# A change to a kernel

A Trainium2 kernel in raw Bass. Each change is traced through the code before it is run; then its result is given, and at the end why.

## The inputs

From the reference program:

~~~python
kernel_name = 'mk_gnn_ffn_d1_gnn_r32_b0f516'
~~~

The reference program's inputs, by name, type and shape:

~~~text
x: float32 [3125, 256]
src: int32 [53125]
dst: int32 [53125]
L0_gnn_Wq: float32 [256, 256]
L0_gnn_bq: float32 [256]
L0_gnn_Wk: float32 [256, 256]
L0_gnn_bk: float32 [256]
L0_gnn_Wv: float32 [256, 256]
L0_gnn_bv: float32 [256]
L0_gnn_Wskip: float32 [256, 256]
L0_gnn_bskip: float32 [256]
L0_gnn_ln1_g: float32 [256]
L0_gnn_ln1_b: float32 [256]
L0_gnn_W1: float32 [256, 1024]
L0_gnn_b1: float32 [1024]
L0_gnn_W2: float32 [1024, 256]
L0_gnn_b2: float32 [256]
L0_gnn_ln2_g: float32 [256]
L0_gnn_ln2_b: float32 [256]
L0_ffn_Wr: float32 [256, 8]
L0_ffn_br: float32 [8]
L0_ffn_W1: float32 [8, 256, 256]
L0_ffn_b1: float32 [8, 256]
L0_ffn_g1: float32 [8, 256]
L0_ffn_be1: float32 [8, 256]
L0_ffn_m1: float32 [8, 256]
L0_ffn_v1: float32 [8, 256]
L0_ffn_W2: float32 [8, 256, 256]
L0_ffn_b2: float32 [8, 256]
L0_ffn_g2: float32 [8, 256]
L0_ffn_be2: float32 [8, 256]
L0_ffn_m2: float32 [8, 256]
L0_ffn_v2: float32 [8, 256]
L0_ffn_Wo: float32 [8, 256, 256]
L0_ffn_bo: float32 [8, 256]
~~~

## The kernel

This version passes the check below. Parts that the changes do not touch are left out, as marked.

~~~python
from contextlib import ExitStack
import concourse.bass as bass
from concourse import mybir
F32 = mybir.dt.float32
BF16 = mybir.dt.bfloat16
F32R = mybir.dt.float32r
I32 = mybir.dt.int32
ALU = mybir.AluOpType
ACT = mybir.ActivationFunctionType
AX = mybir.AxisListType
P = 128
N, HID, E = 3125, 256, 53125
H, D = 4, 64
FF = 4 * HID
NB, BP = 25, 128
# ... lines 16 to 18 left out
KC = HID // P
LT = 2
# ... lines 21 to 23 left out
STEPS = TILES + NB - 1
CP = 8
C = STEPS // CP
SG, SP_ = 2, STEPS // 2
W = LT * CP
CR = 4
RING = CR * CP
R = H * W
# ... lines 32 to 36 left out
PV_LAG = CP + 6
SUM_LAG = CP + 8
ADD_LAG = SUM_LAG + 1
LATE = STEPS - SUM_LAG + 1
NQ, NA, NO = 4, 2, 4
FC = FF // P
CW = 4 * BP
CH = [3, 4, 4, 4, 4, 3, 3]
NC = len(CH)
NPT = NC * FC
S_LAG = 2
NE = 8
XP = [(0, 1), (1, 4), (4, 12), (12, 20), (20, NB)]
EV = TP // 16 * 16
PARTS = [(0, REST // 16 * 16), (REST // 16 * 16, REST)]
RC = -(-REST // 8) * 8
# ... lines 53 to 58 stand in the diff
LATE_R = {2: NC - 2, 5: NC - 1}
NBA = NB - CH[-1] - CH[-2]
BIAS = NC + 2
LG_AT = [g + 2 * (g >= NC - 2) for g in range(NC)]
LG_DONE = (NC, NC + 4)
LN_EPS = 1e-5
BN_EPS = 1e-3
SCALE = float(D) ** -0.5
def held(eng, turn):
    eng.sem_inc(turn, 1)
def project(nc, ctx, io, keep):
    c = ExitStack()
    with c:
        def sb(name, shape, dt=F32):
            return c.enter_context(nc.sbuf_tensor(name, shape, dt))
        def pb(name, shape):
            return c.enter_context(nc.psum_tensor(name, shape, F32))
        def sem(name):
            return ctx.enter_context(nc.semaphore(name))
# ... lines 78 to 97 left out
        before = sb("before", [TP, TG, NB])
# ... lines 99 to 116 left out
        psKV = [pb(f"psKV{b}", [P, 512]) for b in range(3)]
        psT = [pb(f"psT{b}", [P, 512]) for b in range(2)]
        psX = [pb(f"psX{b}", [P, 512]) for b in range(3)]
# ... lines 120 to 125 left out
        s_st, s_mv, s_ve, s_rs = sem("s_st"), sem("s_mv"), sem("s_ve"), sem("s_rs")
# ... lines 127 to 132 left out
        ident, iotaF, iotaP, one = keep["ident"], keep["iotaF"], keep["iotaP"], keep["one"]
        ones = keep["ones"]
        acc, wqs, bqs, onesr = keep["acc"], keep["wqs"], keep["bqs"], keep["onesr"]
# ... lines 136 to 151 left out
        def _(sp):
# ... lines 153 to 159 left out
            def store(t):
                sp.wait_ge(s_row, t + 1)
                sp.dma_start(kv_v[:, t, :], kvst[:, t % KVB, :]).then_inc(s_kvo[t % KVB], 16)
# ... lines 163 to 167 left out
            def word_before(p0, p1):
                with nc.allow_non_contiguous_dma(reason="one word per pair of edge tiles"):
# ... lines 170 to 182 left out
            for t in range(NB):
                store(t)
# ... lines 185 to 191 left out
        def _(pool):
# ... lines 193 to 205 left out
            def roots(k):
                a, b = SGRP[k]
                pool.wait_ge(s_mv, b)
# ... lines 209 to 214 left out
            nc.gpsimd.memset(acc[:, :, HID:HALFW], 0.0)
# ... lines 216 to 232 left out
        def _(act):
# ... lines 234 to 237 left out
            def part(t):
                act.wait_ge(s_tr, t + 1)
                nc.scalar.activation(acc[:, t, 0:HID], psT[t % 2][:, 0:HID], ACT.Copy).then_inc(s_xt, 1)
            for t in range(NB):
                part(t)
                if t == 3:
                    act.dma_start(wqs[:, :, 0:HID], io["L0_gnn_Wq"].rearrange("(k p) n -> p k n", p=P)).then_inc(s_wqs, 16)
                    act.dma_start(wqs[:, :, HID:2 * HID], io["L0_gnn_Wskip"].rearrange("(k p) n -> p k n", p=P)).then_inc(s_wqs, 16)
# ... lines 246 to 251 left out
                if t == AT_PLACES:
                    act.wait_ge(s_tabpe, 3)
                    nc.scalar.activation(by_step(keep["srcI"][:, :]), as_made(psX[0], P), ACT.Copy).then_inc(s_srcI, 1)
                    nc.scalar.activation(by_step(keep["startN"][:, :]), as_made(psX[2], P), ACT.Copy).then_inc(s_srcI, 1)
                if AT_ENDS < t <= AT_ENDS + H:
# ... lines 257 to 260 left out
                    for l in range(LT):
                        nc.scalar.activation(keep["fwd"][:, :, h, 1 + l:W + 1:LT],
                                             psX[2][0:1, l * STEPS:(l + 1) * STEPS].rearrange("p (c j) -> p c j", c=C), ACT.Copy)
        @block.tensor
        def _(pe):
# ... lines 266 to 272 left out
            def products(t):
# ... lines 274 to 276 left out
                for k in range(KC):
                    last = nc.tensor.matmul(psKV[t % 3][:, :], acc[:, t, k * P:(k + 1) * P], wkv[:, k, :],
# ... lines 279 to 319 left out
        def _(dve):
# ... lines 321 to 328 left out
            def aggregate(t):
                dve.wait_ge(s_st, t + 1)
                nc.vector.bn_aggr(mv[:, t, :], st[:, t, :]).then_inc(s_mv, 1)
# ... lines 332 to 335 left out
            def norm(t):
# ... lines 337 to 341 left out
                nc.vector.tensor_scalar(xn[:, t % 4, :], xs[:, t, :], mv[:, t, 0:1], rs[:, t:t + 1],
                                        ALU.subtract, ALU.mult).then_inc(s_xn, 1)
# ... lines 344 to 377 left out
            def tiles():
# ... lines 379 to 382 left out
                nc.vector.tensor_tensor(tidx[:, :], ioGf[:, :], bs[:, :], ALU.subtract).then_inc(s_tile, 1)
                nc.vector.tensor_scalar(bm[:, :], bs[:, :], -float(BP), None, ALU.mult).then_inc(s_tile, 1)
                nc.vector.memset(n0row[:, :], NEG)
                nc.vector.memset(one[:, :], 1.0)
            def query_rows():
                dve.wait_ge(s_wqs, 32)
                for k in range(KC):
                    a = HID + k * P
                    nc.vector.tensor_tensor(wqs[:, k, a:a + P], wqs[:, k, a:a + P], ident[:, :], ALU.add)
                dve.wait_ge(s_bqs, 64)
                nc.vector.tensor_copy(bqs[:, :], bqf[:, :]).then_inc(s_const, 1)
                nc.vector.tensor_copy(onesr[:, :], ones[:, 0:1].broadcast_to([P, P]))
                dve.wait_ge(s_const, 8)
                nc.vector.tensor_tensor(bqs[32:33, :], bqf[32:33, :], bqs[32:33, :], ALU.subtract)
# ... lines 397 to 422 left out
            nxt = n0row[:, 1:LT * STEPS + 1].rearrange("p (c w) -> p c w", w=W)
            pasts = pbrow[:, :].rearrange("p (c w) -> p c w", w=W)
            def backward(h):
# ... lines 426 to 428 left out
                nc.vector.tensor_tensor(keep["bwd"][:, :, h, 1:W + 1], pasts[:, :, ::-1], nxt[:, :, ::-1], ALU.add)
# ... lines 430 to 465 left out
def attend(nc, ctx, io, keep):
    c = ExitStack()
    with c:
        def sb(name, shape, dt=F32):
            return c.enter_context(nc.sbuf_tensor(name, shape, dt))
        def pb(name, shape):
            return c.enter_context(nc.psum_tensor(name, shape, F32))
        def sem(name):
            return ctx.enter_context(nc.semaphore(name))
        ident, iotaF, iotaP, one = keep["ident"], keep["iotaF"], keep["iotaP"], keep["one"]
        q3, acc, brow = keep["q3"], keep["acc"], keep["brow"]
        wqs, bqs, onesr = keep["wqs"], keep["bqs"], keep["onesr"]
        s_kvo, s_drel = keep["s_kvo"], keep["s_drel"]
        dstR, valN = keep["dstR"], keep["valN"]
        ring = sb("ring", [P, W, CR + 1, HALFW])
        stc = sb("stc", [P, 2, H, W])
        ohT = [sb(f"ohT{b}", [BP, W * P], BF16) for b in range(2)]
        noh = sb("noh", [BP, CR])
        oh = sb("oh", [P, NO, LT, BP])
        oh0 = sb("oh0", [1, BP])
        prod = sb("prod", [P, 2, LT * HID])
        alpha = sb("alpha", [P, 2, H, W])
        alm = sb("alm", [P, H, W])
        dif = sb("dif", [P, H, W])
        nrow = sb("nrow", [R, P])
        F1 = sb("F1", [R, P])
        F2 = sb("F2", [R, P])
        B1 = sb("B1", [R, P])
        Gm = sb("Gm", [R, P])
        cin = sb("cin", [R, 1])
        bin_ = sb("bin_", [R, 1])
        carry = sb("carry", [1, H, W + 1])
        back = sb("back", [1, H, W + 1])
        iv = sb("iv", [1, H, W])
        inh = sb("inh", [1, H, W])
        fd = sb("fd", [1, H])
# ... lines 502 to 515 stand in the diff
        s_bc = [sem(f"s_bc{b}") for b in range(2)]
        s_oht, s_noh = sem("s_oht"), sem("s_noh")
        s_qe, s_prod, s_alpha = sem("s_qe"), sem("s_prod"), sem("s_alpha")
        s_mv, s_mp = sem("s_maxv"), sem("s_maxp")
        s_nrow, s_exp, s_fx, s_resc = sem("s_nrow"), sem("s_exp"), sem("s_fx"), sem("s_rescaled")
# ... lines 521 to 527 stand in the diff
        res_v = io["res"].rearrange("(t p) d -> p t d", p=BP)
        drel_row = io["drel"].rearrange("s l -> (s l)")
        block = c.enter_context(nc.Block())
# ... lines 531 to 536 stand in the diff
            return live(i, j - j % CP, fresh, CP)
        def onehot(b, k):
            if b < STEPS - NO:
                return oh[:, b % RING % NO, k, :]
            n = b - (STEPS - NO)
            return prod[:, n // 2, (n % 2) * LT * BP + k * BP:(n % 2) * LT * BP + (k + 1) * BP]
        def shared(i, j):
            return RING * i + j >= STEPS
        @block.sync
        def _(sp):
            def fetch(cc, par, fresh):
                if not fresh:
                    sp.wait_ge(s_qe, CP * (cc - 1))
                    sp.wait_ge(s_noh, cc - 1)
# ... lines 551 to 568 stand in the diff
            sp.dma_start(keep["gf"][:, :, :].rearrange("p (k q) n -> p k (q n)", k=KC),
                         io["L0_gnn_W1"].rearrange("(k p) n -> p k n", p=P)).then_inc(s_w1, 16)
            for n, a in (("g1b", "ln1_g"), ("be1", "ln1_b")):
                sp.dma_start(keep[n][:, :], io["L0_gnn_" + a].partition_broadcast(BP)).then_inc(s_row, 16)
# ... lines 573 to 579 stand in the diff
        @block.gpsimd
        def _(pool):
            def at(i, j, fresh):
                if not live(i, j, fresh):
                    return
                step = RING * i + j
                if fresh and j == 0:
                    for b in range(KVB):
                        pool.wait_ge(s_kvo[b], 16 * len(range(b, NB, KVB)))
                if not (fresh and j < CP):
                    pool.wait_ge(s_prod, step - CP + 1)
                if not (fresh and j < RING - CP):
                    pool.wait_ge(s_agg, step - (RING - CP) + 1)
                for k in range(LT):
                    nc.gpsimd.indirect_dma_start(
                        out=ring[:, LT * (j % CP) + k, j // CP:j // CP + 2, :].rearrange("p t e -> p (t e)"),
                        out_offset=None, in_=io["kv"],
                        in_offset=bass.IndirectOffsetOnAxis(ap=keep["srcI"][:, LT * step + k:LT * step + k + 1], axis=0)
                    ).then_inc(s_kv[j % CP], 16)
            walk(at)
            for b in range(LATE, STEPS):
                if b < STEPS - NO:
                    pool.wait_ge(s_agg, b - NO + 1)
                else:
                    pool.wait_ge(s_alpha, STEPS)
                for k in range(LT):
                    last = nc.gpsimd.tensor_scalar(onehot(b, k), iotaF[:, 0:BP], dstR[:, LT * b + k:LT * b + k + 1],
                                                   None, ALU.is_equal)
# ... lines 608 to 633 stand in the diff
                    if jj == 0:
                        if m == 0:
                            starts(0, 0)
                            act.wait_ge(s_mp, T_IN)
                        else:
                            act.wait_ge(s_mv, NV * (m - 1) + V_FAC)
                        nc.scalar.activation(nrow[:, 0:P], psM[0:R, P:2 * P], ACT.Copy).then_inc(s_nrow, 1)
                        if m + 1 < C:
                            starts(m + 1, (m + 1) % 2)
                    if jj == 6:
                        act.wait_ge(s_mv, NV * m + V_FMIN)
                        nc.scalar.activation(fx[:, :], fm[:, :], ACT.Exp, scale=SCALE).then_inc(s_fx, 1)
                        act.wait_ge(s_mv, NV * m + V_DIFF)
                        out = ring[:, :, (j // CP - 1) % CR, :].rearrange("p w (h e) -> p h w e", h=H)[:, :, :, D]
                        nc.scalar.activation(out, dif[:, :, :], ACT.Exp, scale=SCALE).then_inc(s_exp, 1)
                if live(i, j, fresh, PV_LAG):
                    sj = (j - PV_LAG) % RING
                    bc = CR * i + (j - PV_LAG) // CP
                    act.wait_ge(s_exp, bc + 1)
                    for k in range(LT if shared(i, j) is False else 1):
                        for h in range(H):
                            row = ring[:, LT * (sj % CP) + k, sj // CP, h * HW_:(h + 1) * HW_]
                            last = nc.scalar.activation(row[:, 0:D], row[:, 0:D], ACT.Copy, scale=row[:, D:HW_])
# ... lines 657 to 659 left out
        def _(pe):
            def expand(i, j, fresh):
                step, cc, par, jj = RING * i + j, CR * i + j // CP, j // CP % 2, j % CP
                if jj == 0:
                    pe.wait_ge(s_oht, cc + 1)
                if fresh and j < NB:
                    pe.wait_ge(s_qlo, j + 1)
# ... lines 667 to 669 left out
                for k in range(LT):
                    w = LT * jj + k
                    for part in range(3):
                        last = nc.tensor.matmul(psQ[j % NQ][:, k * HID:(k + 1) * HID], ohT[par][:, w * P:(w + 1) * P],
                                                q3[:, part, bass.ds(blk, 1), :].rearrange("p a d -> p (a d)"),
                                                start=(part == 0), stop=(part == 2))
                last.then_inc(s_qe, 1)
            def marks(m):
                pe.wait_ge(s_stc, m + 1)
                nc.tensor.transpose(psM[0:R, P:2 * P], stc[:, m % 2, :, :].rearrange("p h w -> p (h w)"), ident[:, :])
            def rest(i, j, fresh):
                m = CR * i + j // CP - 1
                jj = j % CP if staged(i, j, fresh) else None
                if live(i, j, fresh, SUM_LAG):
                    b = RING * i + j - SUM_LAG
                    sj = (j - SUM_LAG) % RING
                    pe.wait_ge(s_pv, b + 1)
                    if b >= STEPS - PV_LAG:
                        pe.wait_ge(s_pvd, b - (STEPS - PV_LAG) + 1)
                    if b < LATE:
                        pe.wait_ge(s_oh, b + 1)
# ... lines 691 to 697 stand in the diff
                        last = nc.tensor.matmul(psA[sj % NA][0:BP, 0:HALFW], onehot(b, k),
                                                ring[:, LT * (sj % CP) + k, sj // CP, :], start=(k == 0), stop=(k == LT - 1))
                    last.then_inc(s_agg, 1)
                if jj == 0:
                    pe.wait_ge(s_mv, NV * m + V_ALPHA)
                    if m == 0:
                        marks(0)
                    else:
                        pe.wait_ge(s_nrow, m + 1)
                    nc.tensor.transpose(psM[0:R, 0:P], alm[:, :, :].rearrange("p h w -> p (h w)"), ident[:, :]).then_inc(s_mp, 1)
                if jj == 1:
                    pe.wait_ge(s_mv, NV * m + V_F1)
# ... lines 710 to 723 stand in the diff
                    nc.tensor.transpose(psM[:, GM:GM + R], Gm[:, :], ident[0:R, 0:R]).then_inc(s_mp, 1)
                if jj == 6:
                    pe.wait_ge(s_mv, NV * m + V_DIFF)
# ... lines 727 to 739 stand in the diff
                if live(i, j, fresh):
                    expand(i, j, fresh)
                if fresh and QEARLY + j < NB:
                    project(QEARLY + j)
                if j > 0:
# ... lines 745 to 750 stand in the diff
            nc.vector.memset(psM[0:R, 2 * P:2 * P + 1], 0.0).then_inc(s_set, 1)
            nc.vector.memset(tails, NEG).then_inc(s_set, 1)
            nc.vector.memset(heads, NEG).then_inc(s_set, 1)
            dve.wait_ge(s_set, 3)
            def build(turn, cc, q):
                dve.wait_ge(s_bc[q % 2], 16 * turn + 16)
                nc.vector.tensor_scalar(ohT[q % 2][:, :], ohT[q % 2][:, :], iotaP[0:BP, 0:1], None, ALU.is_equal).then_inc(s_oht, 1)
                dve.wait_ge(s_oht, cc + 1)
# ... lines 759 to 768 stand in the diff
            build(0, 0, 0)
            for t in range(2, QEARLY):
                remainder(t)
                lowest(t - 1)
            def maximum(i, j, part):
                m = CR * i + j // CP - 1
                mpar = (j // CP - 1) % 2
                mv, mp = NV * m, NT * m
                at = (j % CP, part)
                def seen(n):
                    dve.wait_ge(s_mv, mv + n)
                if at == (0, 0):
                    dve.wait_ge(s_alpha, CP * m + CP)
                    nc.vector.tensor_tensor(alm[:, :, :], alpha[:, mpar, :, :],
                                            valN[:, bass.ds(W * m, W)].unsqueeze(1).broadcast_to([P, H, W]), ALU.add).then_inc(s_mv, 1)
                if at == (1, 0):
                    dve.wait_ge(s_mp, mp + T_IN)
                    dve.wait_ge(s_nrow, m + 1)
                    nc.vector.tensor_tensor_scan(out=F1[:, :], data0=nrow[:, 0:P], data1=psM[0:R, 0:P], initial=NEG,
                                                 op0=ALU.add, op1=ALU.max).then_inc(s_mv, 1)
                if at == (2, 1):
                    dve.wait_ge(s_mp, mp + T_TAIL)
                    nc.vector.tensor_tensor_scan(out=carry[:, :, :].rearrange("p h w -> p (h w)"),
                                                 data0=keep["fwd"][:, bass.ds(m, 1), :, :].rearrange("p c h w -> p (c h w)"),
                                                 data1=tails.rearrange("p h w -> p (h w)"),
                                                 initial=NEG, op0=ALU.add, op1=ALU.max).then_inc(s_mv, 1)
                if at == (2, 2):
                    seen(V_CARRY)
# ... lines 797 to 803 stand in the diff
                                                 op0=ALU.add, op1=ALU.max).then_inc(s_mv, 1)
                if at == (3, 2):
                    seen(V_F2)
                    nc.vector.tensor_tensor_scan(out=B1[:, ::-1], data0=psM[0:R, P + 1:2 * P + 1][:, ::-1], data1=F2[:, ::-1], initial=NEG,
                                                 op0=ALU.add, op1=ALU.max).then_inc(s_mv, 1)
                if at == (4, 1):
                    dve.wait_ge(s_mp, mp + T_HEAD)
                    nc.vector.tensor_tensor_scan(out=back[:, :, :].rearrange("p h w -> p (h w)")[:, ::-1],
                                                 data0=keep["bwd"][:, bass.ds(m, 1), :, :].rearrange("p c h w -> p (c h w)"),
                                                 data1=heads.rearrange("p h w -> p (h w)")[:, ::-1],
                                                 initial=NEG, op0=ALU.add, op1=ALU.max).then_inc(s_mv, 1)
                if at == (4, 2):
                    seen(V_BACK)
                    nc.vector.tensor_tensor(iv[:, :, :], back[:, :, 1:W + 1],
                                            keep["nxt"][:, bass.ds(m, 1), :].broadcast_to([1, H, W]), ALU.add).then_inc(s_mv, 1)
                    nc.vector.tensor_tensor(fd[:, :], tails[:, :, 0], back[:, :, 0], ALU.subtract).then_inc(s_mv, 1)
                if at == (5, 0):
                    seen(V_FD)
                    nc.vector.tensor_scalar(fm[:, :], fd[:, :], 0.0, None, ALU.min).then_inc(s_mv, 1)
                    nc.vector.tensor_scalar(oh0[:, :], iotaF[0:1, 0:BP], dstR[0:1, bass.ds(W * m, 1)], None,
# ... lines 824 to 830 stand in the diff
                                                 initial=bin_[:, 0:1], op0=ALU.add, op1=ALU.max).then_inc(s_mv, 1)
                if at == (6, 0):
                    dve.wait_ge(s_mp, mp + T_OUT)
                    nc.vector.tensor_tensor(dif[:, :, :], alm[:, :, :], psM[:, GM:GM + R].rearrange("p (h w) -> p h w", h=H),
                                            ALU.subtract).then_inc(s_mv, 1)
# ... lines 836 to 842 stand in the diff
                cc, q, jj = CR * i + j // CP, j // CP, j % CP
                now = staged(i, j, fresh)
                if live(i, j, fresh, ADD_LAG):
                    b = step - ADD_LAG
                    blk = nc.vector.value_load(brow[0:1, bass.ds(b, 1)], min_val=0, max_val=NB - 1)
                if live(i, j, fresh):
                    dve.wait_ge(s_kv[jj], 16 * LT * (cc + 1))
                    dve.wait_ge(s_qe, step + 1)
                    if not (fresh and j < 2):
                        dve.wait_ge(s_alpha, step - 1)
                    nc.vector.tensor_tensor(prod[:, j % 2, :].rearrange("p (k d) -> p k d", k=LT),
                                            psQ[j % NQ][:, :].rearrange("p (k d) -> p k d", k=LT),
                                            ring[:, LT * jj:LT * jj + LT, q + 1, 0:HID], ALU.mult).then_inc(s_prod, 1)
                if now:
                    maximum(i, j, 0)
                if shared(i, j) and live(i, j, fresh, PV_LAG):
                    bp = step - PV_LAG
                    sp_ = (j - PV_LAG) % RING
                    dve.wait_ge(s_exp, bp // CP + 1)
                    row = ring[:, LT * (sp_ % CP) + 1, sp_ // CP, :].rearrange("p (h e) -> p h e", h=H)
                    nc.vector.tensor_tensor(row[:, :, 0:D], row[:, :, 0:D], row[:, :, D:HW_].broadcast_to([P, H, D]),
                                            ALU.mult).then_inc(s_pvd, 1)
                if live(i, j, fresh, SUM_LAG - 1) and not shared(i, j):
                    bo = step - SUM_LAG + 1
                    sj = (j - SUM_LAG + 1) % RING
                    if not (fresh and j < SUM_LAG - 1 + NO):
                        dve.wait_ge(s_agg, bo - NO + 1)
                    nc.vector.tensor_tensor(oh[:, sj % NO, :, :], iotaF[:, 0:BP].unsqueeze(1).broadcast_to([P, LT, BP]),
                                            dstR[:, bass.ds(LT * bo, LT)].unsqueeze(2).broadcast_to([P, LT, BP]),
                                            ALU.is_equal).then_inc(s_oh, 1)
                if now:
                    maximum(i, j, 1)
                if jj == 6 and live(i, j, fresh, -CP):
                    build(2 * i + (q + 1) // 2, cc + 1, (q + 1) % CR)
                if live(i, j, fresh, ADD_LAG):
                    sj = (j - ADD_LAG) % RING
# ... lines 879 to 884 stand in the diff
                    nc.vector.tensor_tensor(row, row, psA[sj % NA][0:BP, 0:HALFW], ALU.add).then_inc(s_acc, 1)
                if now:
                    maximum(i, j, 2)
                if live(i, j, fresh):
                    dve.wait_ge(s_prod, step + 1)
                    nc.vector.tensor_reduce(alpha[:, q % 2, :, LT * jj:LT * jj + LT].rearrange("p h w -> p w h"),
                                            prod[:, j % 2, :].rearrange("p (k h d) -> p k h d", k=LT, h=H), AX.X, ALU.add
                                            ).then_inc(s_alpha, 1)
                if fresh and QEARLY + j < NB:
                    remainder(QEARLY + j)
                if fresh and QEARLY + j <= NB:
                    lowest(QEARLY + j - 1)
                if (j - ADD_LAG + 1) % CP == 0 and live(i, j, fresh, ADD_LAG - 1):
                    br = step - ADD_LAG + 1
# ... lines 899 to 906 stand in the diff
                    nc.vector.tensor_tensor(row, row, fac[:, :].unsqueeze(2).broadcast_to([BP, H, HW_]), ALU.mult).then_inc(s_resc, 1)
            walk(at)
def tail(nc, ctx, io, keep):
    c = ExitStack()
    with c:
        def sb(name, shape, dt=F32):
            return c.enter_context(nc.sbuf_tensor(name, shape, dt))
        def pb(name, shape):
            return c.enter_context(nc.psum_tensor(name, shape, F32))
        def sem(name):
            return ctx.enter_context(nc.semaphore(name))
        ident, iotaF, iotaP, acc, scT = keep["ident"], keep["iotaF"], keep["iotaP"], keep["acc"], keep["scT"]
# ... lines 919 to 941 left out
        res0 = keep["wqs"][:, :, :].rearrange("p k (t d) -> p (k t) d", d=HID)
# ... lines 943 to 958 left out
        br = sb("br", [BP, NE])
# ... lines 960 to 965 left out
        psF = [pb(f"psF{b}", [P, 512]) for b in range(4)]
        psT = pb("psT2", [P, 512])
        psO = [pb(f"psO{b}", [P, 512]) for b in range(3)]
# ... lines 969 to 977 left out
        s_mv = [sem(f"t_mv{k}") for k in range(3)]
# ... lines 979 to 982 left out
        res_v = io["res"].rearrange("(t p) d -> p t d", p=BP)
# ... lines 984 to 1002 left out
        for g in range(NC):
            T_USES += [("X", g - 2, 0), ("X", g - 2, 1)] if g >= 2 else []
            T_USES += [("T", g + 1, 0), ("T", g + 1, 1)] if g + 1 < NC else []
            T_USES += [("sc",)] if g == 1 else [("R", g - 2)] if g >= 2 else []
        for g in (NC - 2, NC - 1):
            T_USES += [("X", g, 0), ("X", g, 1), ("R", g)]
# ... lines 1009 to 1038 left out
        def _(sp):
            def residual(g):
                if g >= 2:
                    sp.wait_ge(s_yr, g)
                sp.dma_start(res[:, 0:size(g), :], res_v[:, blocks(g), :]).then_inc(s_res, 16)
# ... lines 1044 to 1069 left out
            sp.dma_start(br[:, :], io["L0_ffn_br"].partition_broadcast(BP)).then_inc(s_wr, 16)
# ... lines 1071 to 1082 left out
            for g in range(NC):
                sp.wait_ge(s_ob, o_at["L3", NJ - NC + g, len(banks(g)) - 1] + 1)
                full = size(g) - (1 if g == NC - 1 else 0)
                sp.dma_start(out_f[:, first(g):first(g) + full, :], acc[:, first(g):first(g) + full, 0:HID]).then_inc(s_out, 16)
                if g == NC - 1:
                    for a, b in PARTS:
                        sp.dma_start(out_r[a:b, :], acc[a:b, NB - 1, 0:HID]).then_inc(s_out, 16)
            sp.wait_ge(s_out, 16 * NC + 16 * len(PARTS))
        @block.gpsimd
        def _(pool):
# ... lines 1093 to 1096 left out
            def columns(kind, g, k):
                n = tx_at[kind, g, k]
                pool.wait_ge(s_th, n + 1)
                high = hTh[:, g % 2, k, 0:cols(g)] if kind == "T" else xh[:, k, tokens(g)]
                low = hTl[:, g % 2, k, 0:cols(g)] if kind == "T" else xl[:, k, tokens(g)]
                nc.gpsimd.tensor_tensor(low, tf[:, n % 2, 0:cols(g)], high, ALU.subtract).then_inc(s_tl, 1)
            def gelu_low(p):
                g = p // FC
                pool.wait_ge(s_ev, p + 1)
                nc.gpsimd.tensor_tensor(gTl[:, p % 4, 0:cols(g)], gf[:, p % 4, 0:cols(g)], gTh[:, p % 4, 0:cols(g)],
                                        ALU.subtract).then_inc(s_gl, 1)
            def hidden_low(layer, i, m):
# ... lines 1109 to 1111 left out
                high, low = (h1h, h1l) if layer == 1 else (h2h, h2l)
                nc.gpsimd.tensor_tensor(low[:, i % 2, m, 0:w], gf[:, n % 4, 0:w], high[:, i % 2, m, 0:w], ALU.subtract
                                        ).then_inc(s_gl, 1)
            def weight_low(e, l):
                n = 4 + 3 * e + l
                pool.wait_ge(s_wh, 8 + 3 * e + l + 1)
                nc.gpsimd.tensor_tensor(half(e, l, 1), we[:, n % 4, :].rearrange("p (k n) -> p k n", k=KC), half(e, l, 0),
                                        ALU.subtract).then_inc(s_wl, 1)
# ... lines 1120 to 1159 left out
        def _(act):
            def columns(kind, g, k):
# ... lines 1162 to 1165 left out
                nc.scalar.activation(tf[:, n % 2, 0:cols(g)], psT[:, 0:cols(g)], ACT.Copy)
                high = hTh[:, g % 2, k, 0:cols(g)] if kind == "T" else xh[:, k, tokens(g)]
                nc.scalar.activation(high, psT[:, 0:cols(g)], ACT.Copy).then_inc(s_th, 1)
            def plain(g):
# ... lines 1170 to 1172 left out
                for u in range(size(g)):
                    last = nc.scalar.activation(xn2[:, u, :], acc[:, first(g) + u, 0:HID], ACT.Identity, bias=nm[:, u:u + 1],
# ... lines 1175 to 1201 left out
            def weight_high(e, l):
                n = 4 + 3 * e + l
                act.wait_ge(s_we[n % 4], 16 * (n // 4 + 1))
                nc.scalar.activation(half(e, l, 0), we[:, n % 4, :].rearrange("p (k n) -> p k n", k=KC), ACT.Copy).then_inc(s_wh, 1)
# ... lines 1206 to 1208 left out
            def w1_high(q):
                nc.scalar.activation(w1h[:, q // 2, (q % 2) * CW:(q % 2 + 1) * CW], gf[:, q, :], ACT.Copy).then_inc(s_wh, 1)
# ... lines 1211 to 1215 left out
            for q in range(4):
                act.wait_ge(s_we[q], 16)
                nc.scalar.activation(w2h[:, 2 * q:2 * q + 2, :], we[:, q, :].rearrange("p (m n) -> p m n", m=2), ACT.Copy).then_inc(s_wh, 1)
# ... lines 1219 to 1252 left out
        def _(pe):
# ... lines 1254 to 1270 left out
            def columns(kind, g, k):
                bank_free((kind, g, k))
                pe.wait_ge(s_h if kind == "T" else s_xn, g + 1)
                src = acc[:, blocks(g), :] if kind == "T" else xn2
# ... lines 1275 to 1277 left out
            def router(g):
                bank_free(("R", g))
# ... lines 1280 to 1432 left out
        def _(dve):
            def rows(t, n):
                return t[:, :].unsqueeze(1).broadcast_to([BP, n, HID])
            def x1(t):
                return acc[:, t, 0:HID]
            def values(g):
# ... lines 1439 to 1441 left out
                nc.vector.tensor_tensor(
                    y[:, 0:n, :].rearrange("p t (h d) -> p (t h) d", h=H),
                    acc[:, blocks(g), :].rearrange("p t (h e) -> p (t h) e", h=H)[:, :, 0:D],
# ... lines 1445 to 1456 left out
                last.then_inc(s_mv[0], 1)
                dve.wait_ge(s_mv[0], g + 1)
# ... lines 1459 to 1461 left out
                for u in range(n):
                    last = nc.vector.scalar_tensor_tensor(out=y[:, u, :], in0=y[:, u, :], scalar=mv[:, 0, u, 0:1], in1=g1b[:, :],
                                                          op0=ALU.subtract, op1=ALU.mult)
# ... lines 1465 to 1479 left out
                    nc.vector.tensor_tensor(x1(slice(t, t + w)), psO[o_at["S", g, b] % 3][:, 0:w * HID].rearrange("p (u d) -> p u d", u=w),
                                            x1(slice(t, t + w)), ALU.add).then_inc(s_ob, 1)
            def second_stats(g):
# ... lines 1483 to 1490 left out
                last.then_inc(s_mv[1], 1)
                dve.wait_ge(s_mv[1], g + 1)
# ... lines 1493 to 1495 left out
                for u in range(n):
                    last = nc.vector.scalar_tensor_tensor(out=x1(t + u), in0=x1(t + u), scalar=mv[:, 1, u, 0:1], in1=g2b[:, :],
                                                          op0=ALU.subtract, op1=ALU.mult)
# ... lines 1499 to 1501 left out
            def second_norm(g):
# ... lines 1503 to 1517 left out
                last.then_inc(s_mv[2], 1)
                dve.wait_ge(s_mv[2], g + 1)
# ... lines 1520 to 1527 left out
            def logits(g):
                n = size(g)
                got = psT[:, 0:2 * NE * n].rearrange("p (u e) -> p u e", u=n)
                dve.wait_ge(s_pt, t_at["R", g] + 1)
                nc.vector.tensor_tensor(lg[:, blocks(g), :], got[:, :, 0:NE], br[:, :].unsqueeze(1).broadcast_to([BP, n, NE]),
# ... lines 1533 to 1535 left out
            def softmax_in(part, a, b):
                g = (NC - 3, NC - 1)[part]
                dve.wait_ge(s_pd, td_at["R", g] + 1)
                nc.vector.tensor_reduce(mx[:, a:b], lg[:, a:b, :], AX.X, ALU.max).then_inc(s_lg, 1)
                dve.wait_ge(s_lg, LG_DONE[part] - 1)
                nc.vector.tensor_tensor(lg[:, a:b, :], lg[:, a:b, :], mx[:, a:b].unsqueeze(2).broadcast_to([BP, b - a, NE]),
                                        ALU.subtract).then_inc(s_lg, 1)
# ... lines 1543 to 1550 left out
            def high(layer, i):
                w = cols(i % NC)
                for m in range(KC):
                    n = f_at[f"L{layer}", i, m]
                    dve.wait_ge(s_ev, n + 1)
                    nc.vector.tensor_copy((h1h if layer == 1 else h2h)[:, i % 2, m, 0:w], gf[:, n % 4, 0:w]).then_inc(s_dh, 1)
# ... lines 1557 to 1579 left out
            def across(g):
# ... lines 1581 to 1584 left out
                nc.vector.tensor_tensor(wTl[:, g % 2, 0:w], psT[0:NE, 0:w], wTh[:, g % 2, 0:w], ALU.subtract).then_inc(s_pd, 1)
            def denominators(a, b, done):
                ends = acc[:, a:b, :].rearrange("p t (h e) -> p t h e", h=H)[:, :, :, D]
# ... lines 1588 to 1594 left out
            for a, q in enumerate((0, 2, 1, 3)):
                at = slice(q % 2 * CW, (q % 2 + 1) * CW)
                dve.wait_ge(s_wh, a + 1)
                nc.vector.tensor_tensor(w1l[:, q // 2, at], gf[:, q, :], w1h[:, q // 2, at], ALU.subtract).then_inc(s_wd, 1)
# ... lines 1599 to 1604 left out
            nc.vector.tensor_tensor(b2f[:, :], b2f[:, :], b2a[:, :], ALU.subtract).then_inc(s_b2, 1)
# ... lines 1606 to 1613 left out
            for q in range(4):
                dve.wait_ge(s_wh, 5 + q)
                nc.vector.tensor_tensor(w2l[:, 2 * q:2 * q + 2, :], we[:, q, :].rearrange("p (m n) -> p m n", m=2),
                                        w2h[:, 2 * q:2 * q + 2, :], ALU.subtract).then_inc(s_wd, 1)
            for g in range(NC):
# ... lines 1619 to 1631 left out
                if g == 1:
                    dve.wait_ge(s_prm, 128)
                    dve.wait_ge(s_hvl, 16)
                    for l in range(2):
                        nc.vector.tensor_tensor(sc[:, 2 * l, :], prm[:, 4 * l + 1, :], hv[:, l, :], ALU.mult).then_inc(s_sc, 1)
                        nc.vector.tensor_tensor(tmp[:, l, :], prm[:, 4 * l, :], prm[:, 4 * l + 3, :], ALU.subtract).then_inc(s_sc, 1)
# ... lines 1638 to 1647 left out
                    nc.vector.tensor_tensor(wrs[:, :, NE:2 * NE], wr[:, :, :], wrs[:, :, 0:NE], ALU.subtract).then_inc(s_wrs, 1)
                    nc.vector.tensor_tensor(bol[:, :], bo[:, :], boh[:, :], ALU.subtract).then_inc(s_wrs, 1)
# ... lines 1650 to 1655 left out
            high(1, 0)
            summed(NC - 1)
            for i in range(NJ + 1):
                if i + 1 < NJ:
                    high(1, i + 1)
                if i < NJ:
                    high(2, i)
# ... lines 1663 to 1682 left out
def build(nc, io):
    io = dict(io)
    io["kv"] = nc.dram_tensor("kv_rows", [NPAD, KVW], F32, kind="Internal").ap()
    io["roots"] = nc.dram_tensor("variance_roots", [2, NE * HID], F32, kind="Internal").ap()
    io["res"] = nc.dram_tensor("residual", [NPAD, HID], F32, kind="Internal").ap()
    io["rec"] = nc.dram_tensor("tile_records", [TILES, 3 * TL], F32, kind="Internal").ap()
    io["drel"] = nc.dram_tensor("step_destinations", [STEPS, TL], BF16, kind="Internal").ap()
    with ExitStack() as ctx:
        keep = {}
        def sb(stack, name, shape, dt=F32):
            keep[name] = stack.enter_context(nc.sbuf_tensor("k_" + name, shape, dt))
# ... lines 1694 to 1696 left out
        sb(ctx, "one", [1, 1])
# ... lines 1698 to 1706 left out
        with ExitStack() as summed:
            sb(summed, "acc", [BP, NB, HALFW])
            with ExitStack() as graph:
                sb(graph, "q3", [BP, 3, NB, HID], BF16)
                sb(graph, "wqs", [P, KC, 2 * HID])
                sb(graph, "bqs", [P, 2 * HID], F32R)
                sb(graph, "onesr", [P, P], F32R)
# ... lines 1714 to 1717 left out
                for n in ("fwd", "bwd"):
                    sb(graph, n, [1, C, H, W + 1], BF16)
                sb(graph, "nxt", [1, C, W], BF16)
# ... lines 1721 to 1723 left out
_INS = ["x", "src", "dst"] + ["L0_gnn_" + n for n in (
    "Wq", "bq", "Wk", "bk", "Wv", "bv", "Wskip", "bskip", "ln1_g", "ln1_b", "W1", "b1", "W2", "b2", "ln2_g", "ln2_b")] + [
    "L0_ffn_" + n for n in ("Wr", "br", "W1", "b1", "g1", "be1", "m1", "v1", "W2", "b2", "g2", "be2", "m2", "v2", "Wo", "bo")]
def kernel(**inputs):
# ... lines 1728 to 1733 left out
    for name in _INS:
        a = _np.ascontiguousarray(inputs[name])
        arrays[f"in_{name}"] = a
        io[name] = nc.dram_tensor(f"in_{name}", a.shape, _mybir.dt.from_np(a.dtype), kind="ExternalInput").ap()
    io["out"] = nc.dram_tensor("out_0", (N, HID), _mybir.dt.float32, kind="ExternalOutput").ap()
# ... lines 1739 to 1741 left out
~~~

## The check

Each version is built for the chip and then run in the instruction-level simulator with its race detector on. The run must end, and the outputs must be finite and agree with the reference within bounds. A version can fail by a data race, a semaphore race, a deadlock, NaN or inf, wrong values, a read of memory that it has not written, or a refusal by the build. The simulator fills memory that was never written with NaN and refuses most reads of bytes that still belong to an earlier tile.

## Change 1, to the kernel above

~~~diff
--- before.py
+++ after.py
@@ -53,6 +53,7 @@
 SGRP = [(0, 1), (1, 4), (4, 8), (8, 12), (12, 16), (16, 20), (20, NB)]
 KVB = 4
 QEARLY = 9
+SKIP = 12
 NP = 2 * NE
 NJ = NE * NC
 LATE_X = {(0, 0): (NC - 2, 0), (0, 1): (NC - 2, 1), (3, 1): (NC - 1, 0), (4, 0): (NC - 1, 1)}
@@ -502,14 +503,15 @@
         fm = sb("fm", [1, H])
         fx = sb("fx", [1, H])
         fac = sb("fac", [BP, H])
-        qst = sb("qst", [BP, 2, 2 * HID])
+        qrem = sb("qrem", [BP, 2, HID])
+        skst = sb("skst", [BP, 2, HID])
         psQ = [pb(f"psQ{b}", [P, 512]) for b in range(NQ)]
         psA = [pb(f"psA{b}", [P, 512]) for b in range(NA)]
         psM = pb("psM", [P, 512])
-        psR = pb("psR", [P, 512])
-        tails = psR[0:1, 0:H * (W + 1)].rearrange("p (h w) -> p h w", h=H)
-        heads = psR[0:1, 256:256 + H * (W + 1)].rearrange("p (h w) -> p h w", h=H)
-        GM = 264
+        psS = pb("psS", [P, 512])
+        GM, TAILS, CIN, FAC, HEADS, BIN = 264, 328, 396, 400, 404, 472
+        tails = psM[0:1, TAILS:TAILS + H * (W + 1)].rearrange("p (h w) -> p h w", h=H)
+        heads = psM[0:1, HEADS:HEADS + H * (W + 1)].rearrange("p (h w) -> p h w", h=H)
         s_set = sem("s_set")
         s_stc = sem("s_stc")
         s_kv = [sem(f"s_kv{k}") for k in range(CP)]
@@ -521,7 +523,7 @@
         s_pvd = sem("s_pv_dve")
         s_pv, s_oh, s_ohp, s_agg, s_acc = sem("s_pv"), sem("s_oh"), sem("s_oh_pool"), sem("s_agg"), sem("s_acc")
         s_qp, s_qhi, s_qr1, s_qmid, s_qlo = sem("s_qp"), sem("s_qhi"), sem("s_qr1"), sem("s_qmid"), sem("s_qlo")
-        s_qres, s_zero = sem("s_qres"), sem("s_zero")
+        s_sk, s_skout, s_zero = sem("s_skip"), sem("s_skip_out"), sem("s_zero")
         s_reso = [sem(f"s_reso{b}") for b in range(2)]
         s_w1, s_row, s_hvd, s_res = sem("t_w1"), sem("t_row"), sem("t_hvd"), sem("t_res")
         keep.update(s_w1=s_w1, s_row=s_row, s_hvd=s_hvd, s_res=s_res)
@@ -531,6 +533,8 @@
         def walk(at):
             for place in range(STEPS + ADD_LAG):
                 at(place // RING, place % RING, place < RING)
+        def query(t):
+            return psA[t % NA][:, 0:HID]
         def live(i, j, fresh, lag=0):
             return 0 <= RING * i + j - lag < STEPS
         def staged(i, j, fresh):
@@ -551,18 +555,17 @@
                 sp.dma_start(ohT[par][:, :], drel_row[bass.ds(cc * (W * P), W * P)].partition_broadcast(BP)
                              ).then_inc(s_bc[par], 16)
             def store(t):
-                sp.wait_ge(s_qres, t + 1)
-                sp.dma_start(res_v[:, t, :], qst[:, t % 2, HID:2 * HID]).then_inc(s_reso[t % 2], 16)
+                sp.wait_ge(s_skout, t + 1)
+                sp.dma_start(res_v[:, t, :], skst[:, t % 2, :]).then_inc(s_reso[t % 2], 16)
             sp.wait_ge(s_drel, 16)
             fetch(0, 0, True)
             fetch(1, 1, True)
-            for t in range(QEARLY + CP):
+            for t in range(NB):
+                if t + SKIP + 1 >= 2 * CP and (t + SKIP + 1) % CP == 0 or t == 0:
+                    cc = max(2, (t + SKIP + 1) // CP + 1)
+                    fetch(cc, cc % 2, False)
                 store(t)
-            fetch(2, 0, False)
-            for t in range(QEARLY + CP, NB):
-                store(t)
-            fetch(3, 1, False)
-            sp.wait_ge(s_qp, NB)
+            sp.wait_ge(s_sk, NB)
             for b in range(2):
                 sp.wait_ge(s_reso[b], 16 * len(range(b, NB, 2)))
             sp.dma_start(wqs[:, :, :].rearrange("p k (t d) -> p (k t) d", d=HID)[:, 0:CH[0], :], res_v[:, 0:CH[0], :]).then_inc(s_res, 16)
@@ -573,7 +576,7 @@
             sp.dma_start(keep["b2f"][0:2, :], io["L0_gnn_b2"].partition_broadcast(2)).then_inc(s_row, 16)
             sp.dma_start(keep["b1r"][:, :], io["L0_gnn_b1"].rearrange("(c p) -> c p", p=P)).then_inc(s_row, 16)
             sp.dma_start(io["roots"].rearrange("l (q b) -> q l b", b=16), keep["vf"][:, :, :]).then_inc(s_hvd, 16)
-            for cc in range(CR, C):
+            for cc in range((NB - 1 + SKIP + 1) // CP + 2, C):
                 fetch(cc, cc % 2, False)
             for b in range(2):
                 sp.wait_ge(s_reso[b], 16 * len(range(b, NB, 2)))
@@ -608,26 +611,33 @@
                 last.then_inc(s_ohp, 1)
         @block.scalar
         def _(act):
-            def project_out(t):
+            def high(t):
                 act.wait_ge(s_qp, t + 1)
+                nc.scalar.activation(q3[:, 0, t, :], query(t), ACT.Copy).then_inc(s_qhi, 1)
+            def middle(t):
+                act.wait_ge(s_qr1, t + 1)
+                nc.scalar.activation(q3[:, 1, t, :], qrem[:, t % 2, :], ACT.Copy).then_inc(s_qmid, 1)
+            def skip_out(t):
+                act.wait_ge(s_sk, t + 1)
                 if t >= 2:
-                    act.wait_ge(s_qlo, t - 1)
                     act.wait_ge(s_reso[t % 2], 16 * (t // 2))
-                nc.scalar.activation(qst[:, t % 2, :], psA[t % NA][:, :], ACT.Copy).then_inc(s_qres, 1)
-                act.wait_ge(s_qres, t + 1)
-                nc.scalar.activation(q3[:, 0, t, :], qst[:, t % 2, 0:HID], ACT.Copy).then_inc(s_qhi, 1)
+                nc.scalar.activation(skst[:, t % 2, :], psS[:, 0:HID], ACT.Copy).then_inc(s_skout, 1)
                 nc.scalar.activation(acc[:, t, 0:HID].rearrange("p (k n) -> p k n", k=KC),
                                      iotaF[:, :].unsqueeze(1).broadcast_to([P, KC, P]), ACT.Copy, scale=0.0).then_inc(s_zero, 1)
-                act.wait_ge(s_qr1, t + 1)
-                nc.scalar.activation(q3[:, 1, t, :], qst[:, t % 2, 0:HID], ACT.Copy).then_inc(s_qmid, 1)
             def starts(m, par):
                 nc.scalar.activation(stc[:, par, :, :], keep["startN"][:, bass.ds(W * m, W)].unsqueeze(1).broadcast_to([P, H, W]),
                                      ACT.Copy).then_inc(s_stc, 1)
             for t in range(QEARLY):
-                project_out(t)
+                high(t)
+                if t:
+                    middle(t - 1)
             def at(i, j, fresh):
                 if fresh and QEARLY + j < NB:
-                    project_out(QEARLY + j)
+                    high(QEARLY + j)
+                if fresh and QEARLY + j <= NB:
+                    middle(QEARLY + j - 1)
+                if 0 <= RING * i + j - SKIP - 1 < NB:
+                    skip_out(RING * i + j - SKIP - 1)
                 m = CR * i + j // CP - 1
                 jj = j % CP
                 if staged(i, j, fresh):
@@ -691,7 +701,7 @@
                     else:
                         pe.wait_ge(s_ohp, b - LATE + 1)
                     if fresh and j == SUM_LAG:
-                        pe.wait_ge(s_qres, NB)
+                        pe.wait_ge(s_qr1, NB)
                     if not (fresh and j < SUM_LAG + NA):
                         pe.wait_ge(s_acc, b - NA + 1)
                     for k in range(LT):
@@ -710,14 +720,14 @@
                     nc.tensor.matmul(tails[:, :, 1:W + 1], F1[:, P - 1:P], ident[0:R, 0:R], start=True, stop=True).then_inc(s_mp, 1)
                 if jj == 2:
                     pe.wait_ge(s_mv, NV * m + V_INH)
-                    nc.tensor.matmul(psR[0:R, 128:129], inh[:, :, :].rearrange("p h w -> p (h w)"), one[0:1, 0:1],
+                    nc.tensor.matmul(psM[0:R, CIN:CIN + 1], inh[:, :, :].rearrange("p h w -> p (h w)"), one[0:1, 0:1],
                                      start=True, stop=True).then_inc(s_mp, 1)
                 if jj == 3:
                     pe.wait_ge(s_mv, NV * m + V_B1)
                     nc.tensor.matmul(heads[:, :, 0:W], B1[:, 0:1], ident[0:R, 0:R], start=True, stop=True).then_inc(s_mp, 1)
                 if jj == 4:
                     pe.wait_ge(s_mv, NV * m + V_FD)
-                    nc.tensor.matmul(psR[0:R, 384:385], iv[:, :, :].rearrange("p h w -> p (h w)"), one[0:1, 0:1],
+                    nc.tensor.matmul(psM[0:R, BIN:BIN + 1], iv[:, :, :].rearrange("p h w -> p (h w)"), one[0:1, 0:1],
                                      start=True, stop=True).then_inc(s_mp, 1)
                 if jj == 5:
                     pe.wait_ge(s_mv, NV * m + V_G)
@@ -727,13 +737,19 @@
                     if m + 1 < C:
                         marks(m + 1)
                     pe.wait_ge(s_fx, m + 1)
-                    nc.tensor.matmul(psM[0:BP, 400:400 + H], oh0[:, :], fx[:, :], start=True, stop=True).then_inc(s_mp, 1)
+                    nc.tensor.matmul(psM[0:BP, FAC:FAC + H], oh0[:, :], fx[:, :], start=True, stop=True).then_inc(s_mp, 1)
             def project(t):
                 if t >= NA:
-                    pe.wait_ge(s_qres, t - NA + 1)
+                    pe.wait_ge(s_qr1, t - NA + 1)
                 for k in range(KC):
-                    nc.tensor.matmul(psA[t % NA][:, :], acc[:, t, k * P:(k + 1) * P], wqs[:, k, :], start=(k == 0), stop=False)
-                nc.tensor.matmul(psA[t % NA][:, :], onesr[:, :], bqs[:, :], start=False, stop=True).then_inc(s_qp, 1)
+                    nc.tensor.matmul(query(t), acc[:, t, k * P:(k + 1) * P], wqs[:, k, 0:HID], start=(k == 0), stop=False)
+                nc.tensor.matmul(query(t), onesr[:, :], bqs[:, 0:HID], start=False, stop=True).then_inc(s_qp, 1)
+            def skip(t):
+                if t >= 1:
+                    pe.wait_ge(s_skout, t)
+                for k in range(KC):
+                    nc.tensor.matmul(psS[:, 0:HID], acc[:, t, k * P:(k + 1) * P], wqs[:, k, HID:2 * HID], start=(k == 0), stop=False)
+                nc.tensor.matmul(psS[:, 0:HID], onesr[:, :], bqs[:, HID:2 * HID], start=False, stop=True).then_inc(s_sk, 1)
             for t in range(QEARLY):
                 project(t)
             def at(i, j, fresh):
@@ -745,6 +761,8 @@
                     rest(i, j - 1, fresh)
                 elif not fresh:
                     rest(i - 1, RING - 1, False)
+                if 0 <= RING * i + j - SKIP < NB:
+                    skip(RING * i + j - SKIP)
             walk(at)
         @block.vector
         def _(dve):
@@ -759,10 +777,12 @@
                 nc.vector.tensor_scalar(noh[:, q:q + 1], ohT[q % 2][:, 0:1], -1.0, 1.0, ALU.mult, ALU.add).then_inc(s_noh, 1)
             def remainder(t):
                 dve.wait_ge(s_qhi, t + 1)
-                nc.vector.tensor_tensor(qst[:, t % 2, 0:HID], qst[:, t % 2, 0:HID], q3[:, 0, t, :], ALU.subtract).then_inc(s_qr1, 1)
+                if t >= 2:
+                    dve.wait_ge(s_qlo, t - 1)
+                nc.vector.tensor_tensor(qrem[:, t % 2, :], query(t), q3[:, 0, t, :], ALU.subtract).then_inc(s_qr1, 1)
             def lowest(t):
                 dve.wait_ge(s_qmid, t + 1)
-                nc.vector.tensor_tensor(q3[:, 2, t, :], qst[:, t % 2, 0:HID], q3[:, 1, t, :], ALU.subtract).then_inc(s_qlo, 1)
+                nc.vector.tensor_tensor(q3[:, 2, t, :], qrem[:, t % 2, :], q3[:, 1, t, :], ALU.subtract).then_inc(s_qlo, 1)
             remainder(0)
             remainder(1)
             lowest(0)
@@ -797,7 +817,7 @@
                     nc.vector.tensor_copy(inh[:, :, :], carry[:, :, 0:W]).then_inc(s_mv, 1)
                 if at == (3, 0):
                     dve.wait_ge(s_mp, mp + T_CARRY)
-                    nc.vector.tensor_copy(cin[:, :], psR[0:R, 128:129]).then_inc(s_mv, 1)
+                    nc.vector.tensor_copy(cin[:, :], psM[0:R, CIN:CIN + 1]).then_inc(s_mv, 1)
                 if at == (3, 1):
                     seen(V_CIN)
                     nc.vector.tensor_tensor_scan(out=F2[:, :], data0=nrow[:, 0:P], data1=psM[0:R, 0:P], initial=cin[:, 0:1],
@@ -824,7 +844,7 @@
                                             ALU.is_equal).then_inc(s_mv, 1)
                     dve.wait_ge(s_mp, mp + T_IV)
                     nc.vector.tensor_copy(tails[:, :, 0], carry[:, :, W]).then_inc(s_mv, 1)
-                    nc.vector.tensor_copy(bin_[:, :], psR[0:R, 384:385]).then_inc(s_mv, 1)
+                    nc.vector.tensor_copy(bin_[:, :], psM[0:R, BIN:BIN + 1]).then_inc(s_mv, 1)
                 if at == (5, 1):
                     seen(V_BIN)
                     nc.vector.tensor_tensor_scan(out=Gm[:, ::-1], data0=psM[0:R, P + 1:2 * P + 1][:, ::-1], data1=F2[:, ::-1],
@@ -836,7 +856,7 @@
                 if at == (7, 0):
                     dve.wait_ge(s_mp, mp + T_FAC)
                     at_noh = (j // CP - 1) % CR
-                    nc.vector.tensor_scalar(fac[:, :], psM[0:BP, 400:400 + H], noh[:, at_noh:at_noh + 1], None,
+                    nc.vector.tensor_scalar(fac[:, :], psM[0:BP, FAC:FAC + H], noh[:, at_noh:at_noh + 1], None,
                                             ALU.add).then_inc(s_mv, 1)
             def at(i, j, fresh):
                 step = RING * i + j
@@ -879,6 +899,8 @@
                     dve.wait_ge(s_agg, b + 1)
                     if not (fresh and j < ADD_LAG + 1):
                         dve.wait_ge(s_acc, b)
+                    if b < NB:
+                        dve.wait_ge(s_zero, b + 1)
                     if sj % CP == 0:
                         dve.wait_ge(s_resc, CR * i + (j - ADD_LAG) // CP + 1)
                     row = acc[:, bass.ds(blk, 1), :].rearrange("p a d -> p (a d)")
@@ -899,8 +921,8 @@
                     m = CR * i + (j - ADD_LAG + 1) // CP
                     blk = nc.vector.value_load(brow[0:1, bass.ds(br, 1)], min_val=0, max_val=NB - 1)
                     dve.wait_ge(s_mv, NV * m + V_FAC)
-                    if fresh and j < ADD_LAG:
-                        dve.wait_ge(s_zero, NB)
+                    if br < NB:
+                        dve.wait_ge(s_zero, br + 1)
                     if not (fresh and j < ADD_LAG):
                         dve.wait_ge(s_acc, br)
                     row = acc[:, bass.ds(blk, 1), :].rearrange("p a (h e) -> p (a h) e", h=H)
~~~

### Trace

1. The hunks in order.
- Constant `SKIP = 12`.
- `qst [BP,2,2*HID]` becomes `qrem` and `skst`, each `[BP,2,HID]`. Bank `psR` goes and `psS` comes. `tails`, `heads` and the cin and bin columns move into `psM`.
- `s_qres` becomes `s_sk` and `s_skout`.
- Helper `query(t)` is `psA[t % NA][:, 0:HID]`.
- Sync: stores from `skst`, with fetches of `ohT` inside the store loop; the later fetch range starts elsewhere.
- Scalar: `high`, `middle`, `skip_out`.
- Tensor: the first aggregation waits on `s_qr1`, small matmuls go to `psM`, and `project` is split into `project` and `skip`.
- Vector: `remainder` and `lowest` use `query`/`qrem`, cin/bin/fac are read from `psM`, and `s_zero` is waited per block.

2. Space. `qst` held 2*512*4 = 4096 bytes per partition; the two new buffers hold 2048 + 2048. Banks: 4 psQ + 2 psA + psM + psS = 8, as with psR. Semaphores in attend rise by one; the total stands partly in unseen lines.

3. Columns of `psM`, R = 64. 0:128 is alm, 128:256 starts, 256 the zero, GM 264:328, TAILS 328:396 (4*17 = 68), CIN 396, FAC 400:404, HEADS 404:472, BIN 472. No two overlap, and 473 is below 512.

4. Does a `start=True` matmul in the merged bank damage a neighbour? The PSUM page of the Trainium skill says that it clears written bits over the bank and quadrants, not data. Every matmul or transpose into `psM` is complete in one instruction, so no open sum can lose its bits. The Vector-written column 0 of `tails` and the zero column keep their data.

5. Do two engines now meet in bank `psM`? That page also says that a pair of engines in one bank and quadrant collides even on disjoint columns, so each Tensor write is followed through.
- jj 0: the transpose waits `V_ALPHA` of m, later in Vector order than `V_FAC` of m-1, and for m > 0 `s_nrow` m+1, so Scalar's read is over. For m = 0 Scalar waits `T_IN`.
- F1 waits `s_nrow`, so Scalar is out before Vector reads.
- jj 1: tails matmul waits `V_F1`. The next Vector touch, the carry scan, waits `T_TAIL`.
- jj 2: CIN matmul waits `V_INH`, after the carry scan. The cin copy waits `T_CARRY`.
- The F2 and B1 scans read `psM`; jj 3's heads matmul waits `V_B1`, after both.
- The back scan waits `T_HEAD`; `fd` reads `tails`; jj 4's BIN matmul waits `V_FD`.
- At (5, 0) `tails[:, :, 0]` is written and BIN read after `T_IV`, then the Gm scan; jj 5 waits `V_G`.
- `dif` waits `T_OUT`; jj 6 waits `V_DIFF` before `marks(m + 1)` and fac; the fac read waits `T_FAC`; Scalar's next nrow read waits `V_FAC`.
The chain strictly alternates. The initial memsets are ahead of everything on Vector through `s_set` 3 and reach Tensor through `V_ALPHA`.

6. Query path. `project(t)` for t = 2 waits `s_qr1` 1, which is remainder(0), itself after `s_qhi` 1. So Scalar's and Vector's reads of psA[0] are both finished before the overwrite. For t = 24, `s_qr1` 23 covers remainder(22), same bank. The first aggregation waits `s_qr1` NB = 25, so no query is left in either bank.

7. `qrem` slots. remainder(2) writes slot 0 after `s_qlo` 1, i.e. lowest(0), which waited `s_qmid` 1, so Scalar's middle(0) has read it. lowest(t) reads after `s_qmid` t+1, which follows `s_qr1` t+1. Operands: one PSUM input, one SBUF input, legal for Vector.

8. Can the query order lock? Scalar: high(0), high(1), middle(0), high(2), middle(1) … high(8), middle(7). Vector: remainder 0, 1, lowest 0, build, remainder 2, lowest 1. remainder(1) needs high(1), ahead of middle(0); lowest(0) needs middle(0); high(2) needs project(2), which needs remainder(0). It advances. In the walk, place j issues high(9+j), middle(8+j). middle(8+j) needs remainder(8+j), at Vector place j-1. Place 16 issues middle(24) and lowest(24) through `<= NB`. expand(8) needs `s_qlo` 9, lowest(8) at place 0.

9. Skip path. Tensor place 12+t runs skip(t), Scalar place 13+t runs skip_out(t), t = 0..24, places 12..36 and 13..37. skip(t) waits `s_skout` t; skip_out waits `s_sk` t+1. Single bank psS is thus alternated. At place 12+t Scalar's high needs a project issued ahead of skip at that Tensor place, so no cycle there. `skst[t % 2]` is rewritten after `s_reso[t % 2]` reaches 16*(t//2): t = 2 needs store(0), t = 24 needs 192, twelve even stores, full counts only.

10. Fetches. t = 0 gives cc 2; t = 3 (16) gives 3; t = 11 (24) gives 4; t = 19 (32) gives 5; the later range starts at 37//8 + 2 = 6. No turn is missing or doubled. fetch(3) waits `s_qe` 16, reached at place 15, and `s_noh` 2, from the build at place 6. It is needed by the build at place 22. skip_out(5), place 18, needs store(3) behind it; that is reachable. fetch(5) waits `s_qe` 32 after store(18), place 31; its build is at place 38. fetch(6), needed at place 46, follows stores that end at place 37. No lock.

11. Is `wqs` overwritten while skip still reads it? The load into `wqs` now waits `s_sk` NB, after the last skip matmul; projects are earlier, and the Tensor page says matmuls complete in program order. The residual it reads waits all `s_reso`.

12. Accumulator. Zeroing `acc[:, t, 0:HID]` follows `s_sk` t+1 and high(t)'s wait on `s_qp`, so both matmul readers are finished. Could an add land on a block not yet zeroed? The add of step b waits `s_zero` b+1 and touches `brow[b]`. With STEPS = TILES + NB - 1, a step advances at most one block, so block ≤ b; expand's `s_qlo` j+1 leans on the same bound. b = 0 at place 17 needs skip_out(0), place 13; b = 24 needs 25; beyond, the earlier wait in Vector order covers it. The rescale at br = 0, place 16, waits `s_zero` 1; br = 8 waits 9. Columns HID:HALFW were zeroed by the Pool memset. Closed.

13. Arithmetic. wqs column 0:HID is Wq, HID:2*HID is Wskip plus identity; bqs slices match, and both groups start at k == 0 and end on the bias matmul. The three-part split subtracts the same fp32 values as before, now from PSUM.

14. Weighing. Nothing traced stays open. Riskiest is the merge of tails, heads, cin and bin into `psM`; the waits `V_F1`, `V_INH`, `V_B1`, `V_FD`, `V_G` and `V_DIFF` close it, with `s_zero` b+1 closing the accumulator. The remaining risk lies in lines left out, such as 667 to 669. The forecast is a pass.

Verdict before the run: it passes the check (chance of passing: 88 in 100).

### Result

The version passed the check. It also gave the right result on a Trainium2 chip.

## Why change 1 passed

A near version failed with a data race:

~~~text
PsumBankConflict: PSUM bank conflict (core 0): Activation READ(psA0) and the earlier PE WRITE(psA0) both use PSUM bank 4, partitions 0-31, and nothing orders them: the earlier instruction is PE instruction #138 and engine Activation is only synchronized with PE instructions through #132.
Prior Instruction I-5284 :  PE Matmult out=[dt.float32@psA0_set+256:[[512, 128], [1, 256]]] in=[dt.float32r@k_bqs_set:[[512, 128], [1, 256]], dt.float32r@k_onesr_set:[[128, 128], [1, 128]]] start_tensor_calc=False stop_tensor_calc=True tile_size=(128, 128) tile_position=(0, 0)  update:S[s_qp]++1
[cut]
~~~

From that version to this one (the hunks that bear on the fault; one other is left out):

~~~diff
--- before.py
+++ after.py
@@ -535,7 +535,5 @@
                 at(place // RING, place % RING, place < RING)
         def query(t):
-            return psA[t % NA][:, t // NA % 2 * HID:(t // NA % 2 + 1) * HID]
-        def skipped(t):
-            return psS[:, t % 2 * HID:(t % 2 + 1) * HID]
+            return psA[t % NA][:, 0:HID]
         def live(i, j, fresh, lag=0):
             return 0 <= RING * i + j - lag < STEPS
@@ -742,15 +740,15 @@
                     nc.tensor.matmul(psM[0:BP, FAC:FAC + H], oh0[:, :], fx[:, :], start=True, stop=True).then_inc(s_mp, 1)
             def project(t):
-                if t >= 2 * NA:
-                    pe.wait_ge(s_qr1, t - 2 * NA + 1)
+                if t >= NA:
+                    pe.wait_ge(s_qr1, t - NA + 1)
                 for k in range(KC):
                     nc.tensor.matmul(query(t), acc[:, t, k * P:(k + 1) * P], wqs[:, k, 0:HID], start=(k == 0), stop=False)
                 nc.tensor.matmul(query(t), onesr[:, :], bqs[:, 0:HID], start=False, stop=True).then_inc(s_qp, 1)
             def skip(t):
-                if t >= 2:
-                    pe.wait_ge(s_skout, t - 1)
+                if t >= 1:
+                    pe.wait_ge(s_skout, t)
                 for k in range(KC):
-                    nc.tensor.matmul(skipped(t), acc[:, t, k * P:(k + 1) * P], wqs[:, k, HID:2 * HID], start=(k == 0), stop=False)
-                nc.tensor.matmul(skipped(t), onesr[:, :], bqs[:, HID:2 * HID], start=False, stop=True).then_inc(s_sk, 1)
+                    nc.tensor.matmul(psS[:, 0:HID], acc[:, t, k * P:(k + 1) * P], wqs[:, k, HID:2 * HID], start=(k == 0), stop=False)
+                nc.tensor.matmul(psS[:, 0:HID], onesr[:, :], bqs[:, HID:2 * HID], start=False, stop=True).then_inc(s_sk, 1)
             for t in range(QEARLY):
                 project(t)
~~~

The easiest place to break is bank `psA[t % NA]`. With `NA` = 2, `project(t)` writes the bank that `high(t - 2)` and `remainder(t - 2)` read. `if t >= NA: pe.wait_ge(s_qr1, t - NA + 1)` keeps it right: `s_qr1` t-1 means `remainder(t - 2)` is done, and it waited `s_qhi` t-1, so Scalar's read is done too.

The near version alternated halves of each bank and waited only from `t >= 2 * NA`, for `s_qr1` t-3. So `project(2)` had no wait at all and could write columns 256 on of psA0 while `high(0)` read columns 0 to 255. Disjoint columns do not help. The message names Activation READ(psA0) against a PE write at `psA0_set+256` from `k_bqs_set`, incrementing `s_qp`: the bias matmul of a `project`. The reader is likely `high(t)` and the writer `project(t + 2)`: #132 to #138 is six instructions, two projects of three matmuls if each is one instruction.

The rule, from the message and the PSUM page of the Trainium skill, is that two engines must be ordered per bank and 32-partition quadrant. `skip` had the same pattern in `psS`; no message shows it. In this version `pe.wait_ge(s_skout, t)` closes it.

The trace in hindsight. The forecast was right. Step 6 decided it: `s_qr1` 1 before `project(2)`, 23 before `project(24)`. Step 9 did the same for psS. Step 14 ranked the `psM` merge as riskiest, but the near version broke in psA, which step 6 had already closed.

The recounts agree: 4096 bytes against 2048 + 2048, `HEADS` ending at 472, fetches at t = 0, 3, 11, 19 giving 2, 3, 4, 5, then 6. Step 12's bound that a block is at most b rests on how `brow` is filled, in lines left out. Step 5 rests on the V_ and T_ constants, also left out. The pass settles both for this input in the simulator, and the chip gave the right result.

To carry over. When a change splits or shares a PSUM bank, check that each Tensor write waits for every other engine's read of that bank, whichever columns are read. Alternating column halves gives no second buffer in the same quadrants.
